# First-pass conditioned products with the selected weight as the stationary operand, and the weight scale computed earlier on the vector engine

A Trainium2 kernel in raw Bass, reviewed for correctness before it was run.

## The reference

~~~python
import numpy as np
import jax
import jax.numpy as jnp
def _softmax(x, axis=-1):
    return jax.nn.softmax(x, axis=axis)
def _gelu(x):
    return jax.nn.gelu(x, approximate=True)
def _silu(x):
    return jax.nn.silu(x)
def _sigmoid(x):
    return jax.nn.sigmoid(x)
def _layernorm(x, axis=-1, eps=1e-05):
    m = jnp.mean(x, axis=axis, keepdims=True)
    v = jnp.var(x, axis=axis, keepdims=True)
    return (x - m) / jnp.sqrt(v + eps)
def _scatter_add(tgt, idx, src, axis=0):
    return tgt.at[idx].add(src)
def _segment_sum(src, seg, n):
    return jax.ops.segment_sum(src, seg, n)
kernel_name = 'mk_adaln_ffn_d1_seqx_r4_e41378'
def setup_inputs(seed: int=0):
    np.random.seed(seed)
    _w = jnp.asarray
    def _rec_inputs():
        import jax
        import jax.numpy as jnp
        _rk = jax.random.key(seed)
        x = -7.109e-05 + 0.9999 * jax.random.normal(jax.random.fold_in(_rk, 1), (128, 64, 1024), jnp.float32)
        _lenS = 64 - jax.random.randint(jax.random.fold_in(_rk, 7), (128,), 0, max(1, 64 // 4) + 1, jnp.int32)
        _lenS2 = 64 - jax.random.randint(jax.random.fold_in(_rk, 8), (128,), 0, max(1, 64 // 4) + 1, jnp.int32)
        itok_B_0_15 = jax.random.randint(jax.random.fold_in(_rk, 11), (128,), 0, 16, jnp.int32)
        return (x, itok_B_0_15)
    x, itok_B_0_15 = _rec_inputs()
    def _L0_cond_setup():
        import jax, jax.numpy as jnp
        import numpy as np
        NUM_CONDITIONS = 16
        IN_CH = 64
        OUT_CH = 64
        B = 64
        T = 1024
        key = jax.random.key(seed)
        k_x, k_w, k_c = jax.random.split(key, 3)
        x = jax.random.normal(k_x, (B, IN_CH, T), dtype=jnp.float32)
        bound = float(np.sqrt(6.0 / IN_CH))
        weights = jax.random.uniform(k_w, (NUM_CONDITIONS, IN_CH, OUT_CH), dtype=jnp.float32, minval=-bound, maxval=bound)
        condition = jax.random.randint(k_c, (B,), 0, NUM_CONDITIONS, dtype=jnp.int64)
        return {'x': x, 'weights': weights, 'condition': condition}
    _L0_cond_all = _L0_cond_setup()
    _L0_cond_in = {k: v for k, v in _L0_cond_all.items() if k in ('weights',)}
    del _L0_cond_all
    def _L0_ffn_setup():
        import jax, jax.numpy as jnp
        import numpy as np
        FP8_MAX = 448.0
        EPS = 1e-12
        key = jax.random.key(seed)
        k1, k2 = jax.random.split(key)
        x = jax.random.normal(k1, (4, 512, 1024), dtype=jnp.float32)
        weight = jax.random.normal(k2, (1024, 1024), dtype=jnp.float32) * 0.02
        bias = jnp.zeros((1024,), dtype=jnp.float32)
        return {'x': x, 'weight': weight, 'bias': bias}
    _L0_ffn_all = _L0_ffn_setup()
    _L0_ffn_in = {k: v for k, v in _L0_ffn_all.items() if k in ('weight', 'bias')}
    del _L0_ffn_all
    return {'x': x, 'itok_B_0_15': itok_B_0_15, 'L0_cond_weights': _L0_cond_in['weights'], 'L0_ffn_weight': _L0_ffn_in['weight'], 'L0_ffn_bias': _L0_ffn_in['bias']}
def reference(x, itok_B_0_15, L0_cond_weights, L0_ffn_weight, L0_ffn_bias):
    import jax
    import jax.numpy as jnp
    def _L0_cond_ref(x, weights, condition):
        import jax, jax.numpy as jnp
        import numpy as np
        NUM_CONDITIONS = 16
        IN_CH = 64
        OUT_CH = 64
        B = 64
        T = 1024
        W = weights[condition]
        return jnp.einsum('bct,bcd->bdt', x, W)
    def _L0_ffn_ref(x, weight, bias):
        import jax, jax.numpy as jnp
        import numpy as np
        FP8_MAX = 448.0
        EPS = 1e-12
        input_scale = jnp.maximum(jnp.max(jnp.abs(x)) / FP8_MAX, EPS)
        x_q = jnp.round(jnp.clip(x / input_scale, -FP8_MAX, FP8_MAX))
        weight_scale = jnp.maximum(jnp.max(jnp.abs(weight)) / FP8_MAX, EPS)
        weight_q = jnp.round(jnp.clip(weight / weight_scale, -FP8_MAX, FP8_MAX))
        out_q = jnp.einsum('bsi,oi->bso', x_q, weight_q)
        out = (out_q * (input_scale * weight_scale)).astype(x.dtype) + bias
        return out
    x = x + _L0_ffn_ref(_L0_cond_ref(x, L0_cond_weights, itok_B_0_15), L0_ffn_weight, L0_ffn_bias)
    return x
_drawn_inputs = setup_inputs
def setup_inputs(seed=0):
    import zlib
    import numpy as np
    out = dict(_drawn_inputs(seed))
    spreads = {'L0_ffn_bias': (0.0, 0.1)}
    factors = {}
    for name, (base, spread) in spreads.items():
        noise = np.random.default_rng([zlib.crc32(name.encode()), seed]).standard_normal(out[name].shape)
        drawn = base * np.exp(spread * noise) if base else spread * noise
        out[name] = jnp.asarray(drawn.astype(out[name].dtype))
    for name, factor in factors.items():
        out[name] = (out[name] * factor).astype(out[name].dtype)
    return out
~~~

## The kernel before

This version passed the check below.

~~~python
import concourse.bass as bass
from concourse import mybir
from contextlib import ExitStack
F32 = mybir.dt.float32
F16 = mybir.dt.float16
I16 = mybir.dt.int16
I32 = mybir.dt.int32
ALU = mybir.AluOpType
ACT = mybir.ActivationFunctionType
AX_X = mybir.AxisListType.X
P = 128
BANK = 512
Q_MAX = 448.0
EPS = 1e-12
RING = 8
SELS = 4
KEEP = 36
def adaln_ffn_kernel(nc: bass.Bass, x, cond, cond_w, ffn_w, ffn_b, out):
    B, C, T = x.shape
    NCOND, _, D = cond_w.shape
    O, _ = ffn_w.shape
    PAIRS = B * C // P
    TC = T // P
    OC = O // P
    LATE = PAIRS - KEEP
    HALVES = O // BANK
    TURNS = PAIRS // RING
    MIXED = LATE // (RING // 2)
    GROUPS = PAIRS // SELS
    assert 2 * C == P and D == C and T == 2 * BANK and O == HALVES * BANK and OC == RING
    SCALE_AT = 8
    assert LATE % SELS == 0 and RING == 2 * SELS and MIXED == TURNS - 1 and KEEP - 2 * RING >= SCALE_AT + 3 * SELS
    x_rows = x.rearrange("b c t -> (b c) t")
    out_rows = out.rearrange("b c t -> (b c) t")
    def is_late(turn, r):
        return turn != MIXED and r % 2 == 1
    def pair_at(turn, r):
        if isinstance(turn, int) and turn == MIXED:
            return PAIRS - RING + r
        return turn * SELS + (r // 2 if r % 2 else LATE + r // 2)
    with ExitStack() as ctx:
        def sb(name, shape, dt):
            return ctx.enter_context(nc.sbuf_tensor(name, shape, dt))
        def sem(name):
            return ctx.enter_context(nc.semaphore(name))
        x_ring = sb("x_ring", [P, RING, T], F32)
        y_keep = sb("y_keep", [P, KEEP * T], F32)
        w_qt = sb("w_qt", [P, TC, O], F16)
        bias = sb("bias", [P, O], F32)
        w_all = sb("w_all", [P, NCOND, D], F32)
        w_sel = sb("w_sel", [P, SELS, P], F32)
        x_q = sb("x_q", [P, 2, T], I16)
        cond_in = sb("cond_in", [1, B], I32)
        w_max = sb("w_max", [P, OC], F32)
        y_max = sb("y_max", [P, PAIRS], F32)
        part_max = sb("part_max", [P, 2], F32)
        scal_row = sb("scal_row", [1, 8], F32)
        scal = sb("scal", [P, 4], F32)
        consts = x_q[:, :, :].rearrange("p b t -> p (b t)").bitcast(F32)
        ident = consts[:, 0:P]
        ident16 = consts[:, P:P + P // 2].bitcast(F16)
        ones = consts[0:1, 2 * P:3 * P]
        bias_row = y_keep[0:1, 0:O]
        cond_raw = y_keep[0:1, O:O + B].bitcast(I32)
        RAW = KEEP - 2 * RING
        w_at = RAW * T
        half = OC * T // 2
        w_raw = y_keep[:, w_at:w_at + 2 * half].rearrange("p (c t) -> p c t", c=OC)
        w_int = y_keep[:, w_at + 2 * half:w_at + 3 * half].bitcast(I16)
        w_q = y_keep[:, w_at + 3 * half:w_at + 4 * half].bitcast(F16)
        ps_y = ctx.enter_context(nc.psum_tensor("ps_y", [P, 2, T], F32))
        ps_o = ctx.enter_context(nc.psum_tensor("ps_o", [P, 2, O], F32))
        max_row = ps_o[0:1, 0, 0:P]
        scal_all = ps_o[:, 0, BANK:BANK + 4]
        s_biasrow = sem("bias_row_loaded")
        s_cond = sem("cond_ready")
        s_wcond = sem("cond_w_loaded")
        s_wload = sem("w_loaded")
        s_xload = [sem(f"x_loaded{r}") for r in range(RING)]
        s_stored = [sem(f"out_stored{r}") for r in range(RING)]
        s_zero = sem("consts_zeroed")
        s_ones = sem("ones_ready")
        s_const = sem("consts_ready")
        s_sel = sem("w_sel_ready")
        s_bcast = sem("bias_bcast")
        s_bias = sem("bias_ready")
        s_chain = sem("dve_chain")
        s_pmax = sem("partition_max_ready")
        s_pmaxt = sem("partition_max_transposed")
        s_row = sem("scale_row_ready")
        s_rowb = sem("scale_row_bcast")
        s_scal = sem("scales_ready")
        s_wint = sem("w_rounded")
        s_wclip = sem("w_clipped")
        s_wtr = sem("w_transposed")
        s_round = sem("y_rounded")
        s_biased = sem("x_plus_bias_ready")
        s_xq = sem("x_q_ready")
        s_y = sem("y_done")
        s_yred = sem("y_reduced")
        s_ycopy = sem("y_copied")
        s_wqt = sem("w_qt_ready")
        s_main = sem("product_done")
        s_fin = sem("out_ready")
        block = ctx.enter_context(nc.Block())
        @block.sync
        def _(sp):
            sp.dma_start(bias_row, ffn_b.rearrange("(a o) -> a o", a=1)).then_inc(s_biasrow, 16)
            sp.dma_start(cond_raw, cond.rearrange("(a b) -> a b", a=1)).then_inc(s_cond, 16)
            sp.dma_start(w_all[0:C, :, :], cond_w.rearrange("k c d -> c k d")).then_inc(s_wcond, 16)
            def load_x(turn, r):
                sp.wait_ge(s_y, turn * RING + (r + 1))
                sp.dma_start(x_ring[:, r, :], x_rows[bass.ds((turn * RING + r) * P, P), :]
                             ).then_inc(s_xload[r], 16)
            with sp.Fori(0, OC // 2) as turn:
                for r in range(RING):
                    load_x(turn, r)
                    if r % 4 == 3:
                        c = turn * 2 + r // 4
                        sp.dma_start(y_keep[:, bass.ds(c * T + w_at, T)],
                                     ffn_w[bass.ds(c * P, P), :]).then_inc(s_wload, 16)
            with sp.Fori(OC // 2, TURNS) as turn:
                for r in range(RING):
                    load_x(turn, r)
            for r in range(RING):
                pair = pair_at(0, r)
                sp.wait_ge(s_y, PAIRS + r + 1)
                sp.dma_start(x_ring[:, r, :], x_rows[pair * P:(pair + 1) * P, :]).then_inc(s_xload[r], 16)
            def store(turn, r):
                sp.wait_ge(s_fin, turn * RING + (2 + r + 1))
                sp.dma_start(out_rows[bass.ds(pair_at(turn, r) * P, P), :], x_ring[:, r, :]
                             ).then_inc(s_stored[r], 16)
            def store_and_load(turn, r):
                store(turn - 1 if r < 6 else turn, (r + 2) % RING)
                sp.wait_ge(s_stored[r], turn * 16)
                sp.dma_start(x_ring[:, r, :], x_rows[bass.ds(pair_at(turn, r) * P, P), :]).then_inc(s_xload[r], 16)
            store(0, 0)
            store(0, 1)
            with sp.Fori(1, MIXED) as turn:
                for r in range(RING):
                    store_and_load(turn, r)
            for r in range(RING):
                store_and_load(MIXED, r)
            for r in range(2, RING - 1):
                store(MIXED, r)
            for n in range(HALVES):
                half_out = slice(n * BANK, (n + 1) * BANK)
                sp.wait_ge(s_fin, 2 + PAIRS + n)
                sp.dma_start(out_rows[(PAIRS - 1) * P:, half_out], x_ring[:, RING - 1, half_out]
                             ).then_inc(s_stored[RING - 1], 16)
            for r in range(RING):
                sp.wait_ge(s_stored[r], 16 * (TURNS + (r == RING - 1)))
        @block.gpsimd
        def _(pool):
            pool.memset(ones, 1.0).then_inc(s_ones, 1)
            pool.memset(w_sel[:, :, :], 0.0).then_inc(s_zero, 1)
            pool.memset(ident, 0.0).then_inc(s_zero, 1)
            pool.memset(ident16, 0.0).then_inc(s_zero, 1)
            pool.wait_ge(s_zero, 3)
            for m in (ident, ident16):
                pool.affine_select(out=m, in_=m, compare_op=ALU.not_equal, fill=1.0, base=0,
                                   pattern=[[-1, P]], channel_multiplier=1).then_inc(s_const, 1)
            def select(group, first_pair):
                for q in range(SELS):
                    if q % 2 == 0:
                        _, idx = nc.values_load_multi_w_load_instructions(
                            cond_in[0:1, bass.ds((first_pair + q) * 2, 4)], engines=[mybir.EngineType.Pool],
                            min_val=0, max_val=NCOND - 1,
                            skip_runtime_bounds_check_because="cond_in is clamped to the table's range")
                    pool.wait_ge(s_y, group * SELS + (RING - SELS + q + 1))
                    for h in range(2):
                        last = pool.tensor_copy(w_sel[h * C:(h + 1) * C, q, h * D:(h + 1) * D],
                                                w_all[h * C:(h + 1) * C, bass.ds(idx[2 * (q % 2) + h], 1), :]
                                                .rearrange("p a d -> p (a d)"))
                    last.then_inc(s_sel, 1)
            pool.wait_ge(s_const, 2)
            pool.wait_ge(s_wcond, 17)
            pool.wait_ge(s_cond, 17)
            first = (LATE + SCALE_AT) // SELS
            with pool.Fori(0, first) as group:
                select(group, group * SELS)
            for n in range(3):
                select(first + n, (first + n) * SELS)
                pool.wait_ge(s_scal, 1)
                pool.wait_ge(s_sel, (first + n + 1) * SELS)
                for c in range(3 * n, min(3 * n + 3, OC)):
                    pool.tensor_scalar(w_int[:, c * T:(c + 1) * T], w_raw[:, c, :], scal[:, 0:1], 0.0,
                                       ALU.mult, ALU.add).then_inc(s_wint, 1)
                pool.wait_ge(s_wint, min(3 * n + 3, OC))
            with pool.Fori(first + 3, GROUPS) as group:
                select(group, group * SELS)
            with pool.Fori(GROUPS, GROUPS + LATE // SELS) as group:
                select(group, (group - GROUPS) * SELS)
        def y_of_pair(pe, group, r, sel, buf):
            pe.wait_ge(s_sel, group * SELS + (sel + 1))
            for c in range(TC):
                last = pe.matmul(ps_y[:, buf, c * P:(c + 1) * P], x_ring[:, r, c * P:(c + 1) * P],
                                 w_sel[:, sel, :], start=True, stop=True)
            last.then_inc(s_y, 1)
        def transpose_max(pe, col):
            pe.wait_ge(s_pmax, col + 1)
            pe.transpose(max_row, part_max[:, col:col + 1], ident).then_inc(s_pmaxt, 1)
        def broadcast_scales(pe, col):
            pe.wait_ge(s_row, col + 1)
            pe.matmul(scal_all, ones, scal_row[:, 4:8], start=True, stop=True).then_inc(s_rowb, 1)
        @block.tensor
        def _(pe):
            pe.sem_inc(s_y, RING)
            pe.sem_inc(s_main, 2)
            pe.wait_ge(s_ones, 1)
            pe.wait_ge(s_biasrow, 16)
            for n in range(HALVES):
                last = pe.matmul(ps_o[:, 0, n * BANK:(n + 1) * BANK], ones, bias_row[:, n * BANK:(n + 1) * BANK],
                                 start=True, stop=True)
            last.then_inc(s_bcast, 1)
            def first_y(turn, r):
                pe.wait_ge(s_xload[r], (turn + 1) * 16)
                pe.wait_ge(s_yred, turn * RING + (r + 1))
                y_of_pair(pe, 2 * turn + r // SELS, r, r % SELS, r % 2)
            def kept_y(turn, r):
                pe.wait_ge(s_xload[r], (turn + 1) * 16)
                pe.wait_ge(s_ycopy, turn * RING + r + 1 - LATE)
                y_of_pair(pe, 2 * turn + r // SELS, r, r % SELS, r % 2)
            with pe.Fori(0, LATE // RING) as turn:
                for r in range(RING):
                    first_y(turn, r)
            for r in range(LATE % RING):
                first_y(LATE // RING, r)
            first = LATE + SCALE_AT
            for p in range(LATE, first):
                if p < LATE + 2:
                    pe.wait_ge(s_yred, p + 1)
                kept_y(p // RING, p % RING)
            pe.wait_ge(s_bias, 1)
            transpose_max(pe, 0)
            kept_y(first // RING, first % RING)
            broadcast_scales(pe, 0)
            for r in range(first % RING + 1, RING):
                kept_y(first // RING, r)
            with pe.Fori((LATE + SCALE_AT) // RING + 1, TURNS - 1) as turn:
                for r in range(RING):
                    kept_y(turn, r)
            pe.wait_ge(s_scal, 1)
            pe.wait_ge(s_wclip, 1)
            for r in range(RING):
                pe.wait_ge(s_wqt, r + 1)
                for c in range(TC):
                    last = pe.matmul(ps_o[:, r % 2, c * P:(c + 1) * P], w_q[:, r * T + c * P:r * T + (c + 1) * P],
                                     ident16, start=True, stop=True)
                last.then_inc(s_wtr, 1)
                kept_y(TURNS - 1, r)
            def late_y(turn, r):
                pe.wait_ge(s_xload[r], (turn + (TURNS + 1)) * 16)
                y_of_pair(pe, turn + GROUPS, r, r // 2, (r // 2) % 2)
            def product_half(buf, n, c):
                half_out = slice(n * BANK, (n + 1) * BANK)
                return pe.matmul(ps_o[:, buf, half_out], x_q[:, buf, c * P:(c + 1) * P].bitcast(F16),
                                 w_qt[:, c, half_out], start=(c == 0), stop=(c == TC - 1))
            def product_waits(turn, r):
                pe.wait_ge(s_fin, turn * RING + (r + 1))
                pe.wait_ge(s_xq, turn * RING + (r + 1))
            def product(turn, r):
                product_waits(turn, r)
                for c in range(TC):
                    for n in range(HALVES):
                        last = product_half(r % 2, n, c)
                last.then_inc(s_main, 1)
            pe.wait_ge(s_ycopy, 2 + KEEP - 1)
            late_y(0, 1)
            pe.wait_ge(s_wqt, 2 + OC - 1)
            transpose_max(pe, 1)
            broadcast_scales(pe, 1)
            pe.wait_ge(s_ycopy, 2 + KEEP)
            late_y(0, 3)
            pe.wait_ge(s_wqt, 2 + OC)
            for r in range(RING):
                if is_late(0, r + 1) and r + 1 > 3:
                    late_y(0, r + 1)
                product(0, r)
            with pe.Fori(1, MIXED) as turn:
                for r in range(RING):
                    if is_late(0, r + 1):
                        late_y(turn, r + 1)
                    product(turn, r)
            for r in range(RING - 1):
                product(MIXED, r)
            product_waits(MIXED, RING - 1)
            for n in range(HALVES):
                for c in range(TC):
                    last = product_half((RING - 1) % 2, n, c)
                last.then_inc(s_main, 1)
        @block.scalar
        def _(act):
            act.sem_inc(s_ycopy, 2)
            act.sem_inc(s_wqt, 2)
            act.wait_ge(s_bcast, 1)
            act.activation(bias[:, :], ps_o[:, 0, :], ACT.Copy).then_inc(s_bias, 1)
            def copy_y(n, parity):
                act.wait_ge(s_y, n + (RING + LATE + 1))
                act.activation(y_keep[:, bass.ds(n * T, T)], ps_y[:, parity, :], ACT.Copy).then_inc(s_ycopy, 1)
            with act.Fori(0, RAW // 4) as four:
                for q in range(4):
                    copy_y(four * 4 + q, q % 2)
            act.wait_ge(s_wint, OC)
            for n in range(RAW, RAW + RING):
                copy_y(n, n % 2)
            act.wait_ge(s_wclip, 1)
            for r in range(RING):
                act.wait_ge(s_wtr, r + 1)
                act.activation(w_qt[:, :, r * P:(r + 1) * P], ps_o[:, r % 2, :].rearrange("p (c o) -> p c o", c=TC),
                               ACT.Copy).then_inc(s_wqt, 1)
                if r == RING - 1:
                    act.wait_ge(s_yred, 2 + PAIRS)
                copy_y(RAW + RING + r, r % 2)
            def round_y(step, parity, y):
                act.wait_ge(s_main, step + 1)
                act.activation(x_q[:, parity, :], y, ACT.Copy, scale=scal[:, 1:2]).then_inc(s_round, 1)
            def kept(n):
                return y_keep[:, bass.ds(n * T, T)]
            act.wait_ge(s_scal, 2)
            with act.Fori(0, MIXED) as turn:
                for r in range(RING):
                    if is_late(0, r):
                        act.wait_ge(s_y, turn * SELS + (RING + PAIRS + r // 2 + 1))
                        round_y(turn * RING + r, r % 2, ps_y[:, (r // 2) % 2, :])
                    else:
                        round_y(turn * RING + r, r % 2, kept(turn * SELS + r // 2))
            for r in range(RING):
                round_y(PAIRS - RING + r, r % 2, kept(KEEP - RING + r))
        @block.vector
        def _(dve):
            done = [0]
            def link(ins):
                done[0] += 1
                ins.then_inc(s_chain, 1)
                dve.wait_ge(s_chain, done[0])
            def scales(col):
                dve.wait_ge(s_pmaxt, col + 1)
                link(dve.tensor_reduce(scal_row[:, col:col + 1], max_row, axis=AX_X, op=ALU.max))
                link(dve.tensor_scalar(scal_row[:, 2 + col:3 + col], scal_row[:, col:col + 1], 1.0 / Q_MAX, EPS,
                                       ALU.mult, ALU.max))
                last = dve.reciprocal(scal_row[:, 4 + col:5 + col], scal_row[:, 2 + col:3 + col])
                if col:
                    link(last)
                    last = dve.tensor_tensor(scal_row[:, 6:7], scal_row[:, 2:3], scal_row[:, 3:4], ALU.mult)
                last.then_inc(s_row, 1)
                dve.wait_ge(s_rowb, col + 1)
                dve.tensor_copy(scal[:, :], scal_all).then_inc(s_scal, 1)
            dve.sem_inc(s_yred, 2)
            dve.sem_inc(s_fin, 2)
            link(dve.memset(scal_row[:, :], 0.0))
            dve.wait_ge(s_cond, 16)
            dve.tensor_scalar(cond_in[:, :], cond_raw, 0.0, float(NCOND - 1), ALU.max, ALU.min).then_inc(s_cond, 1)
            dve.wait_ge(s_wcond, 16)
            dve.tensor_copy(w_all[C:P, :, :], w_all[0:C, :, :]).then_inc(s_wcond, 1)
            with dve.Fori(0, LATE // 2) as two:
                for q in range(2):
                    dve.wait_ge(s_y, two * 2 + (RING + q + 1))
                    dve.tensor_reduce(y_max[:, bass.ds(two * 2 + q, 1)], ps_y[:, q, :], axis=AX_X,
                                      op=ALU.max, apply_absolute_value=True).then_inc(s_yred, 1)
            dve.wait_ge(s_wload, 16 * OC)
            link(dve.tensor_reduce(w_max[:, :], w_raw, axis=AX_X, op=ALU.max, apply_absolute_value=True))
            dve.tensor_reduce(part_max[:, 0:1], w_max[:, :], axis=AX_X, op=ALU.max).then_inc(s_pmax, 1)
            def reduce_kept(n):
                dve.wait_ge(s_ycopy, n + (2 + 1))
                dve.tensor_reduce(y_max[:, bass.ds(n + LATE, 1)], y_keep[:, bass.ds(n * T, T)], axis=AX_X,
                                  op=ALU.max, apply_absolute_value=True).then_inc(s_yred, 1)
            with dve.Fori(0, 4) as n:
                reduce_kept(n)
            scales(0)
            with dve.Fori(4, RAW) as n:
                reduce_kept(n)
            dve.wait_ge(s_wint, OC)
            dve.tensor_scalar(w_q[:, :], w_int[:, :], -Q_MAX, Q_MAX, ALU.max, ALU.min).then_inc(s_wclip, 1)
            with dve.Fori(RAW, KEEP - 1) as n:
                reduce_kept(n)
            dve.wait_ge(s_y, RING + PAIRS)
            dve.tensor_reduce(y_max[:, PAIRS - 1:PAIRS], ps_y[:, 1, :], axis=AX_X, op=ALU.max,
                              apply_absolute_value=True).then_inc(s_yred, 1)
            dve.wait_ge(s_yred, 2 + PAIRS)
            dve.tensor_reduce(part_max[:, 1:2], y_max[:, :], axis=AX_X, op=ALU.max).then_inc(s_pmax, 1)
            scales(1)
            dve.wait_ge(s_scal, 2)
            def clip(step, buf):
                dve.wait_ge(s_round, step + 1)
                dve.tensor_scalar(x_q[:, buf, :].bitcast(F16), x_q[:, buf, :], -Q_MAX, Q_MAX, ALU.max, ALU.min
                                  ).then_inc(s_xq, 1)
            def add_bias(turn, r):
                dve.wait_ge(s_xload[r], (turn + (TURNS + 1)) * 16)
                dve.tensor_tensor(x_ring[:, r, :], x_ring[:, r, :], bias[:, :], ALU.add).then_inc(s_biased, 1)
            def finish(step, r, part=slice(0, O), more=0):
                dve.wait_ge(s_main, step + (3 + more))
                dve.wait_ge(s_biased, step + 1)
                dve.scalar_tensor_tensor(x_ring[:, r, part], ps_o[:, r % 2, part], scal[:, 2:3], x_ring[:, r, part],
                                         ALU.mult, ALU.add).then_inc(s_fin, 1)
            clip(0, 0)
            add_bias(0, 0)
            with dve.Fori(0, TURNS - 1) as turn:
                for r in range(RING):
                    clip(turn * RING + (r + 1), (r + 1) % 2)
                    add_bias(turn + (r + 1) // RING, (r + 1) % RING)
                    finish(turn * RING + r, r)
            for r in range(RING - 1):
                clip(PAIRS - RING + r + 1, (r + 1) % 2)
                add_bias(TURNS - 1, r + 1)
                finish(PAIRS - RING + r, r)
            for n in range(HALVES):
                finish(PAIRS - 1, RING - 1, slice(n * BANK, (n + 1) * BANK), n)
def kernel(x, itok_B_0_15, L0_cond_weights, L0_ffn_weight, L0_ffn_bias):
    import numpy as np
    import concourse.bacc as bacc
    from concourse.bass_utils import run_bass_kernel_spmd
    inputs = {"x": x, "cond": itok_B_0_15, "cond_w": L0_cond_weights, "ffn_w": L0_ffn_weight, "ffn_b": L0_ffn_bias}
    nc = bacc.Bacc("TRN2", target_bir_lowering=False, num_devices=1)
    arrays, args = {}, []
    for name, a in inputs.items():
        a = np.ascontiguousarray(a)
        arrays[f"in_{name}"] = a
        args.append(nc.dram_tensor(f"in_{name}", a.shape, mybir.dt.from_np(a.dtype), kind="ExternalInput").ap())
    out = nc.dram_tensor("out", arrays["in_x"].shape, F32, kind="ExternalOutput").ap()
    adaln_ffn_kernel(nc, *args, out)
    result = run_bass_kernel_spmd(nc, [arrays], core_ids=[0])
    return result.results[0]["out"]
~~~

## The change

The first 28 pairs are computed only so that the maximum of |y| can be found; they are recomputed later for the real product. Their orientation is therefore free, and `first_y` now holds `w_sel` stationary and streams `x_ring` in two 512-column matmuls per pair in place of eight 128-column ones. On the vector engine, `scales(0)` now follows one `reduce_kept` in place of four, so the weight scale reaches GpSimd and the weight rounding sooner.

~~~diff
--- before.py
+++ after.py
@@ -215,9 +215,14 @@
             last.then_inc(s_bcast, 1)
             def first_y(turn, r):
                 pe.wait_ge(s_xload[r], (turn + 1) * 16)
                 pe.wait_ge(s_yred, turn * RING + (r + 1))
-                y_of_pair(pe, 2 * turn + r // SELS, r, r % SELS, r % 2)
+                pe.wait_ge(s_sel, turn * RING + (r + 1))
+                for n in range(T // BANK):
+                    some_t = slice(n * BANK, (n + 1) * BANK)
+                    last = pe.matmul(ps_y[:, r % 2, some_t], w_sel[:, r % SELS, :], x_ring[:, r, some_t],
+                                     start=True, stop=True)
+                last.then_inc(s_y, 1)
             def kept_y(turn, r):
                 pe.wait_ge(s_xload[r], (turn + 1) * 16)
                 pe.wait_ge(s_ycopy, turn * RING + r + 1 - LATE)
                 y_of_pair(pe, 2 * turn + r // SELS, r, r % SELS, r % 2)
@@ -364,12 +369,11 @@
             def reduce_kept(n):
                 dve.wait_ge(s_ycopy, n + (2 + 1))
                 dve.tensor_reduce(y_max[:, bass.ds(n + LATE, 1)], y_keep[:, bass.ds(n * T, T)], axis=AX_X,
                                   op=ALU.max, apply_absolute_value=True).then_inc(s_yred, 1)
-            with dve.Fori(0, 4) as n:
-                reduce_kept(n)
+            reduce_kept(0)
             scales(0)
-            with dve.Fori(4, RAW) as n:
+            with dve.Fori(1, RAW) as n:
                 reduce_kept(n)
             dve.wait_ge(s_wint, OC)
             dve.tensor_scalar(w_q[:, :], w_int[:, :], -Q_MAX, Q_MAX, ALU.max, ALU.min).then_inc(s_wclip, 1)
             with dve.Fori(RAW, KEEP - 1) as n:
~~~

## The check

The check is the build for the chip, then a run in the instruction-level simulator with its race detector on. The run must end, and the outputs must be finite and agree with the reference within bounds. The ways it can end:

A. it passes
B. a data race: two accesses to the same memory (SBUF, PSUM or DRAM) that nothing orders, a PSUM bank conflict among them
C. a semaphore race: a wait that different increments can meet, or an increment or clear that is not ordered with a wait and can change what the wait sees
D. deadlock or hang: instructions wait on each other for ever, whether the build finds the cycle, the simulator stops, or the run times out
E. NaN or inf turns up in an output or on the way
F. wrong values: finite, but they differ from the reference by more than the check allows
G. a read of memory that was never written or still holds another tile's data, or an access out of bounds
H. the build refuses the kernel: no space, an operand or instruction that the hardware rules do not allow, or a check of the builder such as low-precision accumulation
I. the chip stops the program with an error

## The review, before the run

Constants: PAIRS = 64, LATE = 28, KEEP = 36, RAW = 20, RING = 8, SELS = 4, TURNS = 8, GROUPS = 16.

**Meaning of the transposed product.** `matmul(ps_y[...], w_sel, x_ring)` gives `w_sel.T @ x`, laid out as [(h, d), t]. The old form gave [t, (h, d)]. `w_sel` is block diagonal: Pool zeroes it and only the diagonal blocks are rewritten, so the values are the same, transposed.

The only reader for pairs 0..27 is the DVE `tensor_reduce` into `y_max`, which feeds a maximum over all partitions and columns. The layout is irrelevant there. The quantised product uses `late_y` and `kept_y`, which still call `y_of_pair` in the old layout. At worst the maximum moves by fp32 rounding, comparable to the reciprocal already in use.

**Operand legality.** The stationary operand is fp32 [128,128] and the moving operand fp32 [128,512]. The output is 512 fp32, exactly one bank: `ps_y` is four banks, and each `some_t` is bank aligned. The bias matmul already uses 512 fp32 moving columns. `start=True, stop=True` falls on separate banks, and T // BANK = 2 covers every column that DVE reads.

**`s_sel` and `w_sel` reuse.** The old wait was (2·turn + r//4)·4 + r%4 + 1 = 8·turn + r + 1, and the new one is `turn * RING + (r + 1)`, the same number. Pool refills slot q of group g at `s_y` ≥ 4g + 5 + q. With the initial 8, that means pair 4(g−1)+q is done. `s_y` is raised once, on the second matmul, after both reads of the slot.

**`x_ring`.** The load of pair p waits for `s_y` ≥ p + 1, so pair p − 8 is done. One increment per pair is kept.

**`ps_y` banks.** `first_y` for pair p waits for `s_yred` ≥ p + 1. With the initial 2, reductions 0..p−2 are done, so buffer p%2 is free. Pairs 28 and 29 keep their explicit `s_yred` waits. Pair 30 waits for `s_ycopy` ≥ 3, so copy 0 is finished.

**Moved `scales(0)`; the place deserving least trust.** DVE now waits for `s_ycopy` ≥ 3, then `s_pmaxt` ≥ 1.
- PE reaches `transpose_max(pe, 0)` after pairs 28..35. Those need ACT copies (`s_ycopy` up to 8), x loads, and `s_sel` up to 36.
- Pool's groups 0..8 supply 36 selections before any wait on `s_scal`. No kept reduction by DVE is needed, so there is no cycle.
- Pair 36 needs `s_sel` 37. Pool runs select(9) before `wait_ge(s_scal, 1)`, and its last `s_y` wait is 44, which is pair 35.
- `broadcast_scales` then needs only `s_row` from DVE.
- The dropped waits gave no unique ordering: `s_pmaxt` already follows PE's wait for `s_ycopy` ≥ 8.

**Reduction counts.** `reduce_kept(0)`, Fori(1, 20) and Fori(20, 35) cover n = 0..34. With the direct reduction of pair 63 and the 28 early ones, that is 64 increments, so `s_yred` reaches 66 = 2 + PAIRS. Each `y_max` column is written once. `done` advances only in unrolled code, so the `s_chain` counts are unchanged.

**Earlier weight rounding.** `w_raw` has been reduced before `s_pmax`. Pool writes `w_int` in y_keep blocks 28..31, while ACT is confined to blocks 0..19 until `s_wint` ≥ 8. The clip into `w_q` and the second write of `scal` still follow DVE's own `s_wint` wait.

**`ps_o` bank use.** PE waits for `s_bias` before it writes `max_row`, so ACT's bias read is over. DVE reads `max_row` after `s_pmaxt`; the scale broadcast goes to the next bank after `s_row`. No other user touches `ps_o` in that stretch.

**Uninitialised reads.** `scal_row` is zeroed and linked before use, and the broadcast of columns 4:8 reads only written bytes. The static `bass.ds(0, T)` form matches other static uses.

Chances: A 0.93, B 0.02, C 0.01, D 0.01, E 0.002, F 0.013, G 0.005, H 0.01, I 0.

Forecast: A.

## The result

The version passed the check.

## Which parts matter

Each of these was run through the same check:

- the change without its part at lines 219 to 219 (from `y_of_pair(pe, 2 * turn + r // SELS, r, r % SELS, r % 2)`) of the kernel before: passed the check
- the change without its part at lines 368 to 371 (from `with dve.Fori(0, 4) as n:`) of the kernel before: passed the check

## Why

Each place examined below, where the two edits could break something, is closed by a line of code. Both runs with one part left out also passed. With the kernel before, all four combinations of the two parts therefore pass, and neither part depends on the other.

**Transposed first products.** `pe.matmul(ps_y[:, r % 2, some_t], w_sel[:, r % SELS, :], x_ring[:, r, some_t], ...)` puts the output channel on partitions, where the old form put time there. For pairs 0..27 the only reader is the DVE `tensor_reduce(..., axis=AX_X, op=ALU.max, apply_absolute_value=True)` into `y_max`. That column then goes into a maximum over all partitions and pairs, so the layout cancels.

Those pairs are computed again by `late_y`, which still calls `y_of_pair`. The same swap in `kept_y` would build, because both layouts are [128, 1024]. The product, however, takes `x_q[:, buf, c * P:(c + 1) * P]` with time on partitions, so the output would be finite and wrong (not run).

**Counts in `first_y`.** The new wait `turn * RING + (r + 1)` equals the old `group * SELS + (sel + 1)` with group 2·turn + r//4 and sel r%4. Had it kept `r % SELS`, pairs in slots 4..7 could have passed four selections early (not run).

`last.then_inc(s_y, 1)` stands after the loop over the two halves, so each pair still raises `s_y` once. Inside the loop it would have counted two per pair. The x loads, Pool's refill of `w_sel` and the DVE reads would then all have been released too soon (not run).

**PSUM.** Each half is 512 fp32 columns, one bank, with its own `start=True`. `s_yred` starts at 2, so `pe.wait_ge(s_yred, turn * RING + (r + 1))` means that pair p starts only once reductions 0..p−2 are done. That frees the buffer of the same parity.

**`scales(0)` after one kept reduction.** DVE now stops at `dve.wait_ge(s_pmaxt, col + 1)` with 28 + 1 reductions done. PE reaches `transpose_max(pe, 0)` only after pairs 28..35.

Of those pairs, only 28 and 29 wait on DVE, through `if p < LATE + 2`, and they need `s_yred` 29 and 30, which is 28 reductions. The rest wait on `s_ycopy`, up to 8, and the six ACT copies behind that count wait only on `s_y`.

Had pair 31 also waited for `s_yred` 32, it would have needed 30 reductions. The old order supplied 32 before `scales(0)`; the new one supplies 29. PE would then stand before its transpose, DVE inside `scales(0)`, and neither would move (not run).

Pool is no obstacle either. Pair 36, which PE runs before `broadcast_scales(pe, 0)`, needs `s_sel` 37, and Pool runs `select(9, ...)` before `pool.wait_ge(s_scal, 1)`.

**Reduction total.** 28 early, `reduce_kept(0)`, 19 from `Fori(1, RAW)`, 15 from `Fori(RAW, KEEP - 1)` and one direct reduction make 64, so `s_yred` reaches 66. A forgotten `Fori(4, RAW)` would have stopped at 63, and `dve.wait_ge(s_yred, 2 + PAIRS)` would have hung (not run).

**Earlier rounding.** Pool's `w_int` is `y_keep` blocks 28..31. Until `s_wint` reaches 8, ACT writes only blocks 0..19, and DVE's kept reductions read only those blocks.

**Not settled.** The runs show passes, with neither error margins nor times. Whether the fp32 maximum keeps the same bits, and whether either part makes the kernel faster, is not shown.

## On a chip

The Trainium skill's page on TensorE allows a moving operand of 128×512 for all dtypes, so the new matmul's moving operand is within the chip's limit. Nothing shown says whether the chip's fp32 sums match the simulator's to the last bit in this orientation, or how much time either part saves.

## The review in hindsight

The forecast was right. Two steps decided it. The first was finding the sole reader of pairs 0..27: "The layout is irrelevant there." The second was the count around the moved block: "No kept reduction by DVE is needed, so there is no cycle." That one rests on `if p < LATE + 2`, which confines the `s_yred` waits of PE's kept pairs to pairs 28 and 29. The review named those two pairs under the PSUM banks but did not carry the line into the deadlock argument, where it matters most.

One statement was thin: the maximum moving "by fp32 rounding, comparable to the reciprocal already in use" was asserted without numbers. The pass shows only that any such shift stays within the check's bounds.

The equality of the old and new `s_sel` waits, the single `s_y` increment and the total of 66 on `s_yred` were all worked out with numbers and hold.

## What to carry to other kernels

When a matmul's operands are swapped, list every reader of its output. The swap keeps the values right only where each reader ignores the layout, as a maximum over everything does, or is changed with it, and equal shapes will not expose a mistake. When a block that waits on another engine moves earlier in a stream, count the increments its own engine has made by then. Compare that count with every wait the other engine, and any engine it waits on in turn, meets before it can answer. Then add the loop ranges again up to the final total.
